# A change to a kernel

A Trainium2 kernel in raw Bass. Each change is traced through the code before it is run; then its result is given, and at the end why.

## The inputs

From the reference program:

~~~python
kernel_name = 'mk_gnn_preln_d4_gnn_r32_98f1df'
~~~

The reference program's inputs, by name, type and shape:

~~~text
x: float32 [50000, 64]
src: int32 [50000]
dst: int32 [50000]
edge_attr_64: float32 [50000, 64]
edge_weight: float32 [50000]
edge_weight1: float32 [50000, 1]
L0_gnn_W_f: float32 [192, 64]
L0_gnn_b_f: float32 [64]
L0_gnn_W_s: float32 [192, 64]
L0_gnn_b_s: float32 [64]
L1_gnn_W1: float32 [129, 64]
L1_gnn_b1: float32 [64]
L1_gnn_W2: float32 [64, 64]
L1_gnn_b2: float32 [64]
L2_gnn_W1l: float32 [64, 320]
L2_gnn_b1l: float32 [320]
L2_gnn_W1r: float32 [64, 320]
L2_gnn_b1r: float32 [320]
L2_gnn_att1: float32 [5, 64]
L2_gnn_bias1: float32 [64]
L2_gnn_W2l: float32 [64, 320]
L2_gnn_b2l: float32 [320]
L2_gnn_W2r: float32 [64, 320]
L2_gnn_b2r: float32 [320]
L2_gnn_att2: float32 [5, 64]
L2_gnn_bias2: float32 [64]
L2_gnn_Wfc: float32 [64, 64]
L2_gnn_bfc: float32 [64]
L3_gnn_W: float32 [64, 64]
L3_gnn_b: float32 [64]
L3_gnn_gamma: float32 [64]
L3_gnn_beta: float32 [64]
~~~

## The kernel

This version passes the check below. Parts that the changes do not touch are left out, as marked.

~~~python
from contextlib import ExitStack
import concourse.bass as bass
from concourse import mybir
F32 = mybir.dt.float32
BF16 = mybir.dt.bfloat16
I32 = mybir.dt.int32
ALU = mybir.AluOpType
ACT = mybir.ActivationFunctionType
AX = mybir.AxisListType
ds = bass.ds
P = 128
N = 50000
E = 50000
C = 64
H = 5
HC = H * C
TILES = 392
FULL = N // P
REST = N - FULL * P
BLK = 4
PAIRS = TILES // (2 * BLK)
# ... lines 22 to 24 left out
RINGS = 7
EXTRA = 200
RING = 4
CT = 98
# ... lines 29 to 37 left out
SLOPE = 0.2
BIG = 1.0e30
NQ = 5
STRIP = 32
# ... lines 42 to 48 left out
    def sem(self, name):
        self.sems.append(self.nc.alloc_semaphore(name))
        return self.sems[-1]
# ... lines 52 to 71 left out
        self.eng, self.sem, self.n = eng, sem, 0
# ... lines 73 to 76 left out
def build(nc, io, out):
    top = ExitStack()
    with top:
        def sb(name, shape, dt=F32, ctx=top):
            return ctx.enter_context(nc.sbuf_tensor(name, shape, dt))
# ... lines 82 to 86 left out
        hsT_d = dram("hsT_d", (2 * PAIRS, 2 * C, 2 * P))
# ... lines 88 to 97 left out
        src_i = sb("src_i", [P, TILES], I32)
        dst_i = sb("dst_i", [P, TILES], I32)
# ... lines 100 to 119 left out
        wcat = [sb(f"wcat{g}", [P, NQ, P]) for g in range(2)]
        bcat = [sb(f"bcat{g}", [P, 2, NQ]) for g in range(2)]
        acat = [sb(f"acat{g}", [P, NQ + 1, STRIP]) for g in range(2)]
# ... lines 123 to 152 left out
def setup(nc, io, S):
    acc, acc3, ident, ones, iota_n, iota_b = (S[k] for k in ("acc", "acc3", "ident", "ones", "iota_n", "iota_b"))
    dstf, rel, src_i, dst_i, gate = (S[k] for k in ("dstf", "rel", "src_i", "dst_i", "gate"))
    lo_i, extra_i, extra_n, extra_lo, eps, dst_d = (S[k] for k in ("lo_i", "extra_i", "extra_n", "extra_lo", "eps", "dst_d"))
    with Phase(nc) as ctx:
        def sb(name, shape, dt=F32):
            return ctx.enter_context(nc.sbuf_tensor(name, shape, dt))
        def sem(name):
            return ctx.sem((name))
# ... lines 162 to 166 left out
        lo, hi, more, upto, base = (sb(n, [1, TILES]) for n in ("lo", "hi", "more", "upto", "base"))
# ... lines 168 to 177 left out
        ends = ctx.enter_context(nc.psum_tensor("ends", [1, TILES], F32))
        lo_all = ctx.enter_context(nc.psum_tensor("lo_all", [P, TILES], F32))
        turned_col = ctx.enter_context(nc.psum_tensor("turned_col", [P, 2, 4], F32))
        counted = ctx.enter_context(nc.psum_tensor("counted", [P, 2, EXTRA], F32))
# ... lines 182 to 192 left out
        weights = []
# ... lines 194 to 196 left out
        for t, name in enumerate(("L0_gnn_W_f", "L0_gnn_W_s")):
            cols = slice(t * C, (t + 1) * C)
# ... lines 199 to 204 left out
        for half in range(2):
            at = slice(half * C, (half + 1) * C)
# ... lines 207 to 210 left out
        for g in range(2):
# ... lines 212 to 223 left out
            for s, side in enumerate("lr"):
                bias = w[f"L2_gnn_b{n}{side}"]
# ... lines 226 to 231 left out
            rows = att.rearrange("h (a c) -> a (h c)", a=1)
# ... lines 233 to 235 left out
            for to, h in enumerate((0, 1, 2, 3, 2, 3, 4, 4, 0, 1)):
                at = slice(3 * STRIP + to, 3 * STRIP + to + 1)
# ... lines 238 to 246 left out
        for half in range(2):
            at = slice(half * C, (half + 1) * C)
# ... lines 249 to 253 left out
        for half in range(2):
            at = slice(half * C, (half + 1) * C)
# ... lines 256 to 258 left out
        with nc.Block() as block:
# ... lines 260 to 299 left out
            def _(dve):
# ... lines 301 to 325 left out
                chain(nc.vector.tensor_copy(dst_i[:, :], clipped[:, :]))
# ... lines 327 to 333 left out
                chain(nc.vector.tensor_copy(hi_i[:, :], ends[:, :]))
# ... lines 335 to 371 left out
                dve.wait_ge(s_weights, 16 * len(weights))
# ... lines 373 to 388 left out
                for g in range(2):
                    low = S["wcat"][g][C:P]
                    chain(nc.vector.tensor_tensor(low[:, 3:5, :], low[:, 3:5, :], S["wl"][g][C:P, 0:2 * P].rearrange("p (q c) -> p q c", q=2), ALU.add))
                    chain(nc.vector.tensor_tensor(low[:, 2, C:P], low[:, 2, C:P], S["wl"][g][C:P, 2 * P:HC], ALU.add))
                    chain(nc.vector.tensor_tensor(S["bcat"][g][:, 0, :], S["bcat"][g][:, 0, :], S["bcat"][g][:, 1, :], ALU.add))
                    chain(nc.vector.tensor_scalar(S["bcat"][g][:, 0, :], S["bcat"][g][:, 0, :], 1.0 - SLOPE, None, ALU.mult))
                    chain(nc.vector.tensor_scalar(att_row[g][:, :], att_row[g][:, :], SLOPE, None, ALU.mult))
                    chain(nc.vector.tensor_tensor(att_row[g][:, :], att_row[g][:, :], S["wcat"][g][:, :, :].rearrange("p q c -> p (q c)"), ALU.mult))
                    heads = att_row[g][:, :].rearrange("p (h c) -> p h c", c=C)
                    for to, of in ((0, 0), (2, 8), (4, 2), (6, 4), (8, 6)):
                        chain(nc.vector.tensor_reduce(S["acat"][g][:, NQ, to:to + 2], heads[:, of:of + 2, :], AX.X, ALU.add))
# ... lines 400 to 402 left out
                    chain(nc.vector.tensor_scalar(S["lin_b"][g][:, :], S["lin_b"][g][:, :], SLOPE, None, ALU.mult))
            @block.tensor
            def _(pe):
# ... lines 406 to 413 left out
                nc.tensor.matmul(ends[:, :], ident[:, P - 1:P], clipped[:, :], start=True, stop=True).then_inc(s_ends, 1)
# ... lines 415 to 417 left out
                for c in range(4):
                    for n, row in enumerate((upto, hi)):
                        mm = nc.tensor.matmul(turned_col[0:CT, n, c:c + 1], row[0:1, c * CT:(c + 1) * CT], ones[0:1, 0:1], start=True, stop=True)
                mm.then_inc(s_ends, 1)
                pe.wait_ge(s_need, 4)
                for n, left in enumerate((None, wide_diff)):
                    for c in range(4):
                        mm = nc.tensor.matmul(counted[:, n, :], ones[0:CT, :] if left is None else left[:, c, :], passed[:, c, :],
                                              start=(c == 0), stop=(c == 3))
                mm.then_inc(s_ends, 1)
def node_pass(nc, S, layer):
    acc3, h_d, x_d, eps, deg_out = S["acc3"], S["h_d"], S["x_d"], S["eps"], S["deg_out"]
    groups = TILES // GRP
    with Phase(nc) as ctx:
        def sem(name):
            return ctx.sem((f"{name}{layer}"))
        def sb(name, shape):
            return [ctx.enter_context(nc.sbuf_tensor(f"{name}{layer}_{k}", shape, F32)) for k in range(2)]
# ... lines 436 to 447 left out
        with nc.Block() as block:
            @block.vector
            def _(dve):
# ... lines 451 to 455 left out
                def body(j, first):
                    for k in range(2):
                        x = acc3[:, ds((2 * j + k) * GRP, GRP), :]
                        nc.vector.tensor_reduce(mean[k][:, :], x, AX.X, ALU.add).then_inc(n_mean[k], 1)
                    for k in range(2):
                        x = acc3[:, ds((2 * j + k) * GRP, GRP), :]
# ... lines 462 to 475 left out
                    for k in range(2):
                        x = acc3[:, ds((2 * j + k) * GRP, GRP), :]
# ... lines 478 to 480 left out
                        if layer == 3:
# ... lines 482 to 485 left out
                            nc.vector.tensor_tensor(sq[k][:, :, :], h[k][:, :, :], bc(dsc[:, ds((2 * j + k) * GRP, GRP)]),
# ... lines 487 to 489 left out
            def _(act):
# ... lines 491 to 493 left out
                def body(j, first):
# ... lines 495 to 499 left out
                    for k in range(2):
# ... lines 501 to 503 left out
                        nc.scalar.activation(rstd[k][:, :], var[k][:, :], ACT.Sqrt, bias=eps[:, 0:1], scale=1.0 / C).then_inc(n_std[k], 1)
                    for k in range(2):
# ... lines 506 to 512 left out
                        nc.scalar.activation(h[k][:, :, :], xc[k][:, :, :], ACT.Relu).then_inc(n_h[k], 1)
                loop(act, groups // 2, body)
            @block.sync
            def _(sp):
                def body(j, first):
                    for k in range(2):
                        g = 2 * j + k
                        if layer == 3:
                            sp.wait_ge(n_add[k], j + 1)
                            sp.dma_start(x_rows[ds(g, 1)].rearrange("g p b c -> (g p) b c"), xs[k][:, :, :]).then_inc(n_out[k], 16)
                            sp.wait_ge(n_dg[k], j + 1)
                            sp.dma_start(h_rows[ds(g, 1)].rearrange("g p b c -> (g p) b c"), sq[k][:, :, :]).then_inc(n_out[k], 16)
                        else:
                            sp.wait_ge(n_h[k], j + 1)
                            sp.dma_start(h_rows[ds(g, 1)].rearrange("g p b c -> (g p) b c"), h[k][:, :, :]).then_inc(n_out[k], 16)
                            if layer == 2:
                                sp.dma_start(x_rows[ds(g, 1)].rearrange("g p b c -> (g p) b c"), acc3[:, ds(g * GRP, GRP), :]).then_inc(n_out[k], 16)
# ... lines 530 to 540 left out
class NodeSums:
    def __init__(self, nc, S, ctx, name, width, more=None):
        self.nc, self.S, self.width, self.more = nc, S, width, more
        self.sums_to = S["acc_h"] if width == C + H else S["acc3"]
        self.hots = [ctx.enter_context(nc.sbuf_tensor(f"hot_{name}_{k}", [P, BLK, WIN * P], F32)) for k in range(2)]
        self.parts = [ctx.enter_context(nc.psum_tensor(f"part_{name}_{k}", [P, 2, WIN, MOVED], F32)) for k in range(2)]
        self.apart, self.hot_ready, self.summed, self.added = (ctx.sem(f"{n}_{name}") for n in ("apart", "hot_ready", "summed", "added"))
    def hot(self, act, n, k):
        need(act, self.summed, BLK * (n - 1))
        for t in range(BLK):
            ins = self.nc.scalar.activation(self.hots[k][:, t, :], self.S["iota_n"][:, :], ACT.Abs, scale=-1.0,
                                            bias=self.S["rel"][:, ds(n * BLK + t, 1)])
        ins.then_inc(self.apart, 1)
        act.wait_ge(self.apart, n + 1)
        self.nc.scalar.activation(self.hots[k][:, :, :], self.hots[k][:, :, :], ACT.Relu, scale=-1.0, bias=1.0).then_inc(self.hot_ready, 1)
    def multiply(self, pe, n, k, m):
        need(pe, self.hot_ready, n + 1)
        for t in range(BLK):
            if t % 2 == 0:
                need(pe, self.added, BLK * (n - 1) + t + 2)
            for w in range(WIN):
                mm = self.nc.tensor.matmul(self.parts[t // 2][:, t % 2, w, :], self.hots[k][:, t, w * P:(w + 1) * P], m[:, t, :],
                                           start=True, stop=True)
            if t % 2:
                mm.then_inc(self.summed, 2)
    def windows(self, dve, n):
        return self.nc.values_load_multi_w_load_instructions(self.S["lo_i"][0:1, ds(n * BLK, BLK)], engines=(dve.engine,),
                                                             min_val=0, max_val=TILES - 1)[1]
    def add(self, dve, n, los):
        for t in range(BLK):
            if t % 2 == 0:
                dve.wait_ge(self.summed, BLK * n + t + 2)
            need(dve, self.added, BLK * n + t)
            part = self.parts[t // 2]
            x = self.sums_to[:, ds(los[t], WIN), :]
            ins = self.nc.vector.tensor_tensor(x, x, part[:, t % 2, :, 0:x.shape[2]], ALU.add)
            if self.more is not None:
# ... lines 578 to 591 stand in the diff
    m_rows = m_d.rearrange("(g b p) c -> g p b c", p=P, b=BLK)
    LAST_E = E - (NB - 1) * BLK * P
    with Phase(nc) as ctx:
        name = "e0"
        def sem(n):
            return ctx.sem(f"{n}_{name}")
        def ring(n, shape, count=RINGS):
            return [ctx.enter_context(nc.sbuf_tensor(f"{n}_{name}_{k}", shape, F32)) for k in range(count)]
        def ps(n, shape, count=2):
            return [ctx.enter_context(nc.psum_tensor(f"{n}_{name}_{k}", shape, F32)) for k in range(count)]
        z, att, m = ring("z", [P, BLK, 2 * C]), ring("att", [P, BLK, C]), ring("m", [P, BLK, MOVED])
        zT, aT = ring("zT", [P, BLK * P], 2), ring("aT", [P, 2 * P], 2)
        ef, sg, ab, ln = (ring(n, [P, BLK, C], 2) for n in ("ef", "sg", "ab", "ln"))
        zTp, aTp, pre = ps("zTp", [P, BLK * P], 1)[0], ps("aTp", [P, 2 * P], 1)[0], ps("pre", [P, 2, 4, 2 * C])
        sums = NodeSums(nc, S, ctx, name, C)
        gathered, att_in, m_out = ([sem(f"{n}_{k}_") for k in range(RINGS)] for n in ("gathered", "att_in", "m_out"))
        z_used, zT_ready, att_used, aT_ready, pre_ready, m_ready = (
            sem(n) for n in ("z_used", "zT_ready", "att_used", "aT_ready", "pre_ready", "m_ready"))
        f_step, s_step, sg_ready, soft_ready, s_blank = (sem(n) for n in ("f_step", "s_step", "sg_ready", "soft_ready", "s_blank"))
        def by_half(x):
            return x[:, :, :].rearrange("p (q h) c -> p h q c", h=2)
        with nc.Block() as block:
            @block.gpsimd
            def _(pool):
                gather_rows(nc, S, pool, h_d, (S["src_i"], S["dst_i"]), z, z_used, gathered)
            @block.sync
            def _(sp):
                def load(n, u):
                    k = u % RINGS
                    need(sp, att_used, n - RINGS + 1)
                    sp.dma_start(att[k][:, :, :], io["edge_attr_64"][ds(n * BLK * P, BLK * P), :].rearrange("(b p) c -> p b c", p=P)).then_inc(att_in[k], 32)
# ... lines 623 to 627 left out
                def store(n, u):
                    sp.wait_ge(m_ready, n + 1)
                    sp.dma_start(m_rows[ds(n, 1)].rearrange("g p b c -> (g p) b c")[:, :, 0:C], m[u % RINGS][:, :, 0:C]).then_inc(m_out[u % RINGS], 16)
# ... lines 631 to 647 left out
            def _(pe):
                def turn(n, u, i):
                    k = u % RINGS
                    pe.wait_ge(gathered[k], 32 * BLK * (2 * i + u // RINGS + 1))
# ... lines 652 to 654 left out
                    tr.then_inc(z_used, 1)
# ... lines 656 to 660 left out
                def project(n, u):
# ... lines 662 to 667 left out
                    for half in range(2):
                        nc.tensor.matmul(pre[k][:, half, 0:2, :].rearrange("p q c -> p (q c)"), S["ones3"][:, :], S["bias3"][:, :], start=True, stop=False,
                                         skip_group_check=True)
                    for t in range(BLK):
                        nc.tensor.matmul(pre[k][:, t % 2, t // 2, :], zT[k][:, t * P:(t + 1) * P], S["w0"][:, :], start=False, stop=False,
                                         skip_group_check=True)
                    for t in range(BLK):
                        rows, q = slice(t % 2 * C, (t % 2 + 1) * C), t // 2
                        mm = nc.tensor.matmul(pre[k][:, t % 2, q, :], aT[k][rows, q * P:(q + 1) * P], S["w0a"][rows, :], start=False, stop=True,
                                              skip_group_check=True)
                    mm.then_inc(pre_ready, 1)
# ... lines 679 to 690 left out
            def _(act):
                def copies(n, u):
                    k = u % 2
                    act.wait_ge(z_used, n + 1)
                    need(act, pre_ready, n - 1)
                    nc.scalar.copy(zT[k][:, :], zTp[:, :]).then_inc(zT_ready, 1)
                    act.wait_ge(att_used, n + 1)
                    nc.scalar.copy(aT[k][:, :], aTp[:, :]).then_inc(aT_ready, 1)
                def gates(n, u):
# ... lines 700 to 703 left out
                    nc.scalar.activation(by_half(ef[k]), pre[k][:, :, 0:2, 0:C], ACT.Exp, scale=-1.0).then_inc(f_step, 1)
                    act.wait_ge(s_step, 2 * n + 1)
                    nc.scalar.activation(ab[k][:, :, :], ab[k][:, :, :], ACT.Exp, scale=-1.0).then_inc(s_step, 1)
                    act.wait_ge(f_step, 2 * n + 1)
                    nc.scalar.activation(ef[k][:, :, :], ef[k][:, :, :], ACT.Ln, bias=1.0).then_inc(f_step, 1)
                    act.wait_ge(s_step, 2 * n + 2)
                    nc.scalar.activation(ln[k][:, :, :], ab[k][:, :, :], ACT.Ln, bias=1.0).then_inc(sg_ready, 1)
                    act.wait_ge(f_step, 2 * n + 2)
                    for t in range(BLK):
                        nc.scalar.activation(sg[k][:, t, :], ef[k][:, t, :], ACT.Exp, scale=-1.0,
                                             bias=S["gate"][:, ds(n * BLK + t, 1)]).then_inc(sg_ready, 1)
# ... lines 715 to 724 left out
            def _(dve):
# ... lines 726 to 729 left out
                def message(n, u):
                    k = u % 2
                    dve.wait_ge(sg_ready, (BLK + 1) * n + 1)
                    for half in range(2):
                        part = by_half(ln[k])[:, half]
                        nc.vector.scalar_tensor_tensor(out=part, in0=pre[k][:, half, 0:2, C:2 * C], scalar=0.0, in1=part,
# ... lines 736 to 753 left out
def plain_edges(nc, io, S):
# ... lines 755 to 758 left out
    with Phase(nc) as ctx:
        name = "e1"
        def sem(n):
            return ctx.sem(f"{n}_{name}")
        def ring(n, shape, count=RINGS, dt=F32):
            return [ctx.enter_context(nc.sbuf_tensor(f"{n}_{name}_{k}", shape, dt)) for k in range(count)]
        def one(n, shape, dt=F32):
            return ring(n, shape, 1, dt)[0]
        def ps(n, shape, count=2):
            return [ctx.enter_context(nc.psum_tensor(f"{n}_{name}_{k}", shape, F32)) for k in range(count)]
        z, m, aux = ring("z", [P, BLK, 2 * C]), ring("m", [P, BLK, MOVED]), ring("aux", [2, 2 * P])
        zT, uT = ring("zT", [P, BLK * P], 2), ring("uT", [P, 2 * P], 2)
        zTp, uTp, mp, count = ps("zTp", [P, BLK * P]), ps("uTp", [P, 2 * P]), ps("mp", [P, BLK, C], 1)[0], ps("count", [P, TILES], 1)[0]
        sums = NodeSums(nc, S, ctx, name, WIDTH, S["deg_in"])
# ... lines 773 to 775 left out
        gathered, aux_in, m_out = ([sem(f"{n}_{k}_") for k in range(RINGS)] for n in ("gathered", "aux_in", "m_out"))
        z_used, zT_ready, u_ready, uT_ready, mp_ready, m_ready, lo_hi, counted = (
            sem(n) for n in ("z_used", "zT_ready", "u_ready", "uT_ready", "mp_ready", "m_ready", "lo_hi", "counted"))
        s_blank, s_pre, s_zero = sem("s_blank"), sem("s_pre"), sem("s_zero")
        with nc.Block() as block:
            @block.gpsimd
            def _(pool):
                gather_rows(nc, S, pool, h_d, (S["src_i"], S["dst_i"]), z, z_used, gathered)
            @block.sync
            def _(sp):
                ew = io["edge_weight1"].rearrange("n a -> a n")
                def load(n, u):
                    k = u % RINGS
                    need(sp, u_ready, n - RINGS + 1)
                    sp.dma_start(aux[k][:, :], io["edge_weight1"][ds(n * BLK * P, BLK * P), :].rearrange("(h e) a -> h (e a)", h=2)).then_inc(aux_in[k], 32)
# ... lines 791 to 795 left out
                def store(n, u):
                    sp.wait_ge(m_ready, n + 1)
                    sp.dma_start(m_rows[ds(n, 1)].rearrange("g p b c -> (g p) b c")[:, :, 0:WIDTH], m[u % RINGS][:, :, 0:WIDTH]).then_inc(m_out[u % RINGS], 16)
# ... lines 799 to 815 left out
            def _(pe):
                def turn(n, u, i):
                    k = u % RINGS
                    pe.wait_ge(gathered[k], 32 * BLK * (2 * i + u // RINGS + 1))
# ... lines 820 to 822 left out
                    tr.then_inc(z_used, 1)
                def second(n, u):
                    pe.wait_ge(uT_ready, n + 1)
                    need(pe, m_ready, n)
                    for q in range(2):
                        mm = nc.tensor.matmul(mp[:, :, :].rearrange("p (h q) c -> p q h c", h=2)[:, q], uT[u % 2][:, q * P:(q + 1) * P], S["w1b"][:, :],
                                              start=True, stop=True)
                    mm.then_inc(mp_ready, 1)
                def degrees(n, u):
                    pe.wait_ge(lo_hi, n + 1)
                    for t in range(BLK):
                        mm = nc.tensor.matmul(count[:, :], hot_lo[u % 2][:, t, :], hot_hi[u % 2][:, t, :],
                                              start=(isinstance(n, int) and n == 0 and t == 0), stop=False, skip_group_check=True)
                    mm.then_inc(counted, 1)
# ... lines 837 to 839 left out
                def first_layer(n, u, i):
# ... lines 841 to 845 left out
                    for half in range(2):
                        mm = nc.tensor.matmul(uTp[u % 2][half * C:(half + 1) * C, :], S["w1"][:, :], zT[u % 2][:, half * 2 * P:(half + 1) * 2 * P],
                                              start=False, stop=True, skip_group_check=True)
                    mm.then_inc(u_ready, 1)
# ... lines 850 to 866 left out
            def _(act):
                def body(n, u, i):
                    k = u % 2
                    act.wait_ge(z_used, n + 1)
                    need(act, u_ready, n - 1)
                    nc.scalar.copy(zT[k][:, :], zTp[k][:, :]).then_inc(zT_ready, 1)
# ... lines 873 to 876 left out
                    nc.scalar.activation(uT[k][:, :], uTp[k][:, :], ACT.Relu, bias=S["b1"][:, 0:1]).then_inc(uT_ready, 1)
# ... lines 878 to 880 left out
            def _(dve):
# ... lines 882 to 888 left out
                nc.vector.tensor_single_scalar(lo[:, :], S["src_i"][:, :], P - 1, ALU.bitwise_and).then_inc(s_pre, 1)
                nc.vector.tensor_single_scalar(hi[:, :], S["src_i"][:, :], 7, ALU.logical_shift_right).then_inc(s_pre, 1)
# ... lines 891 to 895 left out
                def digits(n, u):
                    need(dve, counted, n - 1)
                    for t in range(BLK):
                        at = ds(n * BLK + t, 1)
                        nc.vector.tensor_scalar(hot_lo[u % 2][:, t, :], S["iota_n"][:, 0:P], lof[:, at], None, ALU.is_equal)
                        ins = nc.vector.tensor_scalar(hot_hi[u % 2][:, t, :], S["iota_b"][:, :], hif[:, at], None, ALU.is_equal)
# ... lines 902 to 920 left out
def copied_edges(nc, S):
    m_rows = S["m_d"].rearrange("(g b p) c -> g p b c", p=P, b=BLK)
    with Phase(nc) as ctx:
        name = "e3"
        z = [ctx.enter_context(nc.sbuf_tensor(f"z_{name}_{k}", [P, BLK, MOVED], F32)) for k in range(RINGS)]
        sums = NodeSums(nc, S, ctx, name, C)
        gathered, stored = ([ctx.sem(f"{n}_{name}_{k}") for k in range(RINGS)] for n in ("gathered", "stored"))
        s_clear = ctx.sem(f"s_clear_{name}")
        with nc.Block() as block:
            @block.gpsimd
            def _(pool):
                for n in range(NB):
# ... lines 933 to 936 left out
                    for t in range(BLK):
                        nc.gpsimd.indirect_dma_start(
                            out=z[k][:, t, 0:C], out_offset=None, in_=S["h_d"][:, :],
                            in_offset=bass.IndirectOffsetOnAxis(ap=S["src_i"][:, n * BLK + t:n * BLK + t + 1], axis=0)).then_inc(gathered[k], 16)
            @block.sync
            def _(sp):
                def body(n, u, i):
                    k = u % RINGS
                    sp.wait_ge(gathered[k], 16 * BLK * (2 * i + u // RINGS + 1))
                    sp.dma_start(m_rows[ds(n, 1)].rearrange("g p b c -> (g p) b c")[:, :, 0:C], z[k][:, :, 0:C]).then_inc(stored[k], 16)
# ... lines 947 to 950 left out
            def _(pe):
                pe.wait_ge(s_clear, 1)
                def body(n, u, i):
                    pe.wait_ge(gathered[u % RINGS], 16 * BLK * (2 * i + u // RINGS + 1))
# ... lines 955 to 970 left out
def extra_pass(nc, S, which):
    m_d = S["m_d"]
    sums_to = S["acc_h"] if which in (2, 3) else S["acc3"]
    more = S["deg_in"] if which == 1 else None
    width = {0: C, 1: C + 1, 2: C + H, 3: C + H, 4: C}[which]
    with Phase(nc) as ctx:
        name = f"r{which}"
        m = [ctx.enter_context(nc.sbuf_tensor(f"m_{name}_{k}", [P, width], F32)) for k in range(RING)]
        at = [ctx.enter_context(nc.sbuf_tensor(f"at_{name}_{k}", [P, 1], F32)) for k in range(RING)]
        hot = [ctx.enter_context(nc.sbuf_tensor(f"hot_{name}_{k}", [P, WIN * P], F32)) for k in range(RING)]
        part = [ctx.enter_context(nc.psum_tensor(f"part_{name}_{k}", [P, WIN, width], F32)) for k in range(RING)]
# ... lines 982 to 988 left out
        def load(eng, row, i):
            return nc.values_load_multi_w_load_instructions(S["extra_i"][0:1, row, ds(i * RING - RING, RING)], engines=(eng.engine,),
                                                            min_val=0, max_val=TILES - 1)[1]
        with nc.Block() as block:
            @block.sync
            def _(sp):
                for k in range(RING):
                    sp.sem_inc(summed[k], 1)
                def body(i):
                    a = load(sp, 0, i)
                    for k in range(RING):
                        sp.wait_ge(summed[k], i)
                        sp.dma_start(m[k][:, :], m_rows[ds(a[k], 1), :, 0:width].rearrange("a p c -> (a p) c")).then_inc(m_in[k], 16)
                all_turns(sp, body)
            @block.tensor
            def _(pe):
                def body(i):
                    for k in range(RING):
# ... lines 1007 to 1009 left out
                        for w in range(WIN):
                            mm = nc.tensor.matmul(part[k][:, w, :], hot[k][:, w * P:(w + 1) * P], m[k][:, :], start=True, stop=True)
                        mm.then_inc(summed[k], 1)
                all_turns(pe, body)
            @block.vector
            def _(dve):
                for k in range(RING):
                    dve.sem_inc(added[k], 1)
                def body(i):
                    a, b = load(dve, 0, i), load(dve, 1, i)
                    for k in range(RING):
                        nc.vector.tensor_tensor(at[k][:, :], S["dstf"][:, ds(a[k], 1)], S["extra_lo"][:, ds(i * RING - RING + k, 1)],
                                                ALU.subtract).then_inc(at_ready[k], 1)
                    for k in range(RING):
                        dve.wait_ge(at_ready[k], i)
                        nc.vector.tensor_scalar(hot[k][:, :], S["iota_n"][:, :], at[k][:, 0:1], None, ALU.is_equal).then_inc(hot_ready[k], 1)
                    for k in range(RING):
                        dve.wait_ge(summed[k], i + 1)
                        if k > 0:
                            dve.wait_ge(added[k - 1], i + 1)
                        x = sums_to[:, ds(b[k], WIN), :]
                        ins = nc.vector.tensor_tensor(x, x, part[k][:, :, 0:x.shape[2]], ALU.add)
                        if more is not None:
                            y = more[:, ds(b[k], WIN), :]
                            ins = nc.vector.tensor_tensor(y, y, part[k][:, :, C:width], ALU.add)
                        ins.then_inc(added[k], 1)
                    dve.wait_ge(added[RING - 1], i + 1)
                all_turns(dve, body)
def attention_logits(nc, S, g):
    table = S["h_d"] if g == 0 else S["g_d"]
    ident, wcat, bcat, acat, lin_b = (S["ident"], *(S[n][g] for n in ("wcat", "bcat", "acat", "lin_b")))
    with Phase(nc) as ctx:
        name = f"l{g}"
        def sems(n, count=2):
            return [ctx.sem((f"{n}_{name}_{k}")) for k in range(count)]
        def sb(n, shape, count=2):
            return [ctx.enter_context(nc.sbuf_tensor(f"{n}_{name}_{k}", shape, F32)) for k in range(count)]
        z, zT, logit = sb("z", [P, BLK, P], RINGS), sb("zT", [P, BLK * P]), sb("logit", [P, BLK * P])
        leak = sb("leak", [P, NQ, BLK * P])
        zTp = [ctx.enter_context(nc.psum_tensor(f"zTp_{name}_{k}", [P, BLK * P], F32)) for k in range(2)]
        tp = [ctx.enter_context(nc.psum_tensor(f"tp_{name}_{q}", [P, BLK * P], F32)) for q in range(NQ)]
        alp = ctx.enter_context(nc.psum_tensor(f"alp_{name}", [P, BLK * P], F32))
# ... lines 1052 to 1068 stand in the diff
                        sp.dma_start(S["al_d"][at:at + rows, ds(n * BLK * P, BLK * P)],
                                     logit[k][strip * STRIP:strip * STRIP + rows, :]).then_inc(al_out[k], 16)
                def body(n, u, i):
# ... lines 1072 to 1077 stand in the diff
                    sp.wait_ge(hs_out[k], 32 * (NB // 2))
                    sp.wait_ge(al_out[k], 64 * (NB // 2))
            @block.tensor
            def _(pe):
                def contract(n, k):
                    pe.wait_ge(leak_ready, NQ * (n + 1))
# ... lines 1084 to 1091 stand in the diff
                    need(pe, zT_ready, n - 1)
                    for t in range(BLK):
                        tr = nc.tensor.transpose(zTp[u % 2][:, t * P:(t + 1) * P], z[u % RINGS][:, t, :], ident[:, :])
# ... lines 1095 to 1108 stand in the diff
            def _(act):
                def body(n, u, i):
                    need(act, alp_ready, n - 1)
                    for q in range(NQ):
                        act.wait_ge(t_ready, NQ * n + q + 1)
                        nc.scalar.activation(leak[u % 2][:, q, :], tp[q][:, :], ACT.Relu, bias=bcat[:, 0, q:q + 1],
                                             scale=1.0 - SLOPE).then_inc(leak_ready, 1)
                blocks(act, body)
            @block.vector
            def _(dve):
                def take_logits(n, k, turns):
                    dve.wait_ge(alp_ready, n + 1)
                    need(dve, al_out[k], 64 * turns)
                    nc.vector.tensor_scalar(logit[k][:, :], alp[:, :], lin_b[:, 0:1], None, ALU.add).then_inc(logit_ready, 1)
                def body(n, u, i):
                    k = u % 2
                    dve.wait_ge(z_used, n + 1)
                    need(dve, alp_ready, n - 1)
                    need(dve, hs_out[k], 32 * (UN // 2 * i + u // 2))
                    nc.vector.tensor_copy(zT[k][:, :], zTp[k][:, :]).then_inc(zT_ready, 1)
                    if has(n, 1):
                        take_logits(n - 1, 1 - k, UN // 2 * i + (u - 1) // 2)
                blocks(dve, body)
                take_logits(NB - 1, 1, NB // 2 - 1)
def softmax_stats(nc, S, g):
    acc, al, als, ident, ones, dst_d = S["acc"], S["al"], S["als"], S["ident"], S["ones"], S["dst_d"]
    R, W, T, G = SP_ROWS, SCAN_W, SCAN_T, SCAN_G
    with Phase(nc) as ctx:
        name = f"s{g}"
        views = [acc[0:R, k * W:(k + 1) * W] for k in range(12)]
        lg, ls, prev, nxt, fwd, bwd, pen_f, pen_b, mx, own, tot, gap = views
        dst_own, dst_prev, dst_next = own.bitcast(I32), prev.bitcast(I32), nxt.bitcast(I32)
        def sb(n, shape):
            return ctx.enter_context(nc.sbuf_tensor(f"{n}_{name}", shape, F32))
        flag = sb("flag", [R, 2])
        carry = sb("carry", [R, 2])
        row = sb("row", [1, 4, R])
        pt = [ctx.enter_context(nc.psum_tensor(f"pt_{name}_{k}", [P, 4, P], F32)) for k in range(4)]
        prow = ctx.enter_context(nc.psum_tensor(f"prow_{name}", [1, 4, P], F32))
        pcol = ctx.enter_context(nc.psum_tensor(f"pcol_{name}", [P, 2], F32))
# ... lines 1149 to 1153 left out
        with nc.Block() as block:
            @block.sync
            def _(sp):
# ... lines 1157 to 1159 left out
                for part, (e, x) in enumerate(((lg, ls), (mx, pen_f))):
                    for to, h, at in ((e, 0, 0), (e, 2, 4), (e, 4, 6), (x, 0, 8), (x, 2, 2), (x, 4, 7)):
                        count = 1 if h == 4 else 2
                        sp.dma_start(to[h * T:(h + count) * T, :],
                                     S["al_d"][part * 2 * H + at:part * 2 * H + at + count, :].rearrange("h (t e) -> (h t) e", e=W)).then_inc(s_in, 16)
            @block.tensor
            def _(pe):
                for turn in range(2):
# ... lines 1168 to 1173 left out
                    for n in range(2):
                        mm = nc.tensor.matmul(pcol[0:R, n:n + 1], row[0:1, n, :], ones[0:1, 0:1], start=True, stop=True)
                    mm.then_inc(s_q, 1)
# ... lines 1177 to 1191 left out
            def _(dve):
# ... lines 1193 to 1204 left out
                def both_ways(data, gain_f, gain_b, op0, op1, start, turn):
                    rev = slice(None, None, -1)
# ... lines 1207 to 1215 left out
                    ends = row[0:1, 0:4, :].rearrange("a n (h t) -> a n h t", t=T)
                    chain(nc.vector.memset(ends[:, 2, :, 0:1], start))
                    chain(nc.vector.memset(ends[:, 3, :, T - 1:T], start))
# ... lines 1219 to 1223 left out
                    chain(nc.vector.memset(ends[:, 0, :, 0:1], start))
                    chain(nc.vector.memset(ends[:, 1, :, T - 1:T], start))
# ... lines 1226 to 1254 left out
def attention_messages(nc, S, g):
# ... lines 1256 to 1259 left out
    with Phase(nc) as ctx:
        name = f"m{g}"
        def sem(n):
            return ctx.sem(f"{n}_{name}")
        def ring(n, shape, count=RINGS):
            return [ctx.enter_context(nc.sbuf_tensor(f"{n}_{name}_{k}", shape, F32)) for k in range(count)]
        hs, m = ring("hs", [P, 2 * P]), ring("m", [P, BLK, MOVED])
        prod, half_sum = ring("prod", [P, BLK, HC], 2), ring("half_sum", [P, BLK, 2, C], 2)
        xl = [ctx.enter_context(nc.psum_tensor(f"xl_{name}_{t}", [P, 2, 512], F32)) for t in range(3)]
        sums = NodeSums(nc, S, ctx, name, C + H)
# ... lines 1270 to 1274 left out
        with nc.Block() as block:
            @block.sync
            def _(sp):
                def load(n, u):
                    need(sp, xl_ready, 2 * (n - RINGS + 1))
                    sp.dma_start(hs[u % RINGS][:, :], S["hsT_d"][ds(n, 1)].rearrange("g c e -> (g c) e")).then_inc(hs_in[u % RINGS], 16)
                def store(n, u):
                    sp.wait_ge(m_ready, n + 1)
                    sp.wait_ge(als_in, n + 1)
                    sp.dma_start(m_rows[ds(n, 1), :, :, 0:C + H].rearrange("g p b c -> (g p) b c"), m[u % RINGS][:, :, 0:C + H]).then_inc(m_out[u % RINGS], 16)
# ... lines 1285 to 1294 left out
            def _(pe):
                def project(n, u):
                    for q in range(2):
                        need(pe, weighted, 2 * n if q else 2 * n - 3)
                        for half in range(2):
                            rows = slice(half * C, (half + 1) * C)
                            mm = nc.tensor.matmul(xl[slot(u, q)][:, half, 0:HC], hs[u % RINGS][rows, q * P:(q + 1) * P], wl[rows, :], start=True, stop=True)
                        mm.then_inc(xl_ready, 1)
# ... lines 1303 to 1317 left out
            def _(act):
                def body(n, u, i):
# ... lines 1320 to 1322 left out
                    nc.scalar.copy(m[u % RINGS][:, :, C:C + H], als[:, ds(n * BLK, BLK), :]).then_inc(als_in, 1)
                blocks(act, body)
            @block.vector
            def _(dve):
                nc.vector.memset(S["acc"][:, 0:HALF], 0.0).then_inc(s_clear, 1)
                dve.wait_ge(s_clear, 2)
                def weigh(n, u):
# ... lines 1330 to 1332 left out
                    for q in range(2):
                        dve.wait_ge(xl_ready, 2 * n + q + 1)
                        nc.vector.tensor_tensor(heads[:, 2 * q:2 * q + 2], xl[slot(u, q)][:, :, 0:HC].rearrange("p t (h c) -> p t h c", h=H),
                                                wide(al[:, ds(n * BLK + 2 * q, 2), :], 3, C), ALU.mult).then_inc(weighted, 1)
# ... lines 1337 to 1362 left out
def attention_nodes(nc, S, g):
    acc3, acc_h, deg_in, ident = S["acc3"], S["acc_h"], S["deg_in"], S["ident"]
    table = S["h_d"] if g == 0 else S["g_d"]
    rows_in = table.rearrange("(g b p) c -> g p b c", p=P, b=BLK)
# ... lines 1367 to 1369 left out
    with Phase(nc) as ctx:
# ... lines 1371 to 1373 left out
        def sem(n):
            return ctx.sem(f"{n}_{name}")
        def sb(n, shape, count=2):
            return [ctx.enter_context(nc.sbuf_tensor(f"{n}_{name}_{k}", shape, F32)) for k in range(count)]
# ... lines 1378 to 1381 left out
        xl = [ctx.enter_context(nc.psum_tensor(f"xl_{name}_{t}", [P, 2, 512], F32)) for t in range(2)]
        gTp = ctx.enter_context(nc.psum_tensor(f"gTp_{name}", [P, 2 * P], F32))
        fcp = ctx.enter_context(nc.psum_tensor(f"fcp_{name}", [P, BLK, C], F32))
# ... lines 1385 to 1392 left out
        with nc.Block() as block:
# ... lines 1394 to 1414 left out
            def _(pe):
# ... lines 1416 to 1421 left out
                def project(n, k):
                    pe.wait_ge(hT_ready, n + 1)
                    for q in range(2):
                        need(pe, weighted, 2 * n + q - 1)
                        for half in range(2):
                            rows = slice(half * C, (half + 1) * C)
                            mm = nc.tensor.matmul(xl[q][:, half, 0:HC], hT[k][rows, q * P:(q + 1) * P], wl[rows, :], start=True, stop=True)
# ... lines 1429 to 1435 left out
                def last_layer(n, k):
                    pe.wait_ge(gT_ready, n + 1)
                    need(pe, x_done, n)
                    for q in range(2):
                        mm = nc.tensor.matmul(fcp[:, 2 * q:2 * q + 2, :].rearrange("p t c -> p (t c)"), gT[k][:, q * P:(q + 1) * P], wfc[:, :],
# ... lines 1441 to 1495 left out
            def _(dve):
# ... lines 1497 to 1500 left out
                def add_up(n, k):
# ... lines 1502 to 1512 left out
                    here = rest[k][:, :, :] if g == 0 else acc_h[:, ds(tiles, BLK), 0:C]
# ... lines 1514 to 1534 left out
def finish(nc, S, out):
# ... lines 1536 to 1542 left out
    with Phase(nc) as ctx:
# ... lines 1544 to 1546 left out
        def sem(n):
            return ctx.sem((f"{n}_{name}"))
        def sb(n, shape, count=2):
            return [ctx.enter_context(nc.sbuf_tensor(f"{n}_{name}_{k}", shape, F32)) for k in range(count)]
        def one(n, shape):
            return ctx.enter_context(nc.sbuf_tensor(f"{n}_{name}", shape, F32))
        din, fold = one("din", [P, TILES]), one("fold", [P, P])
        sums, squares = one("sums", [P, NB]), one("squares", [P, NB])
        col = one("col", [P, 8])
        total, mean, neg_mean, std, scale, shift, neg_scale, neg_shift = (col[:, i:i + 1] for i in range(8))
# ... lines 1557 to 1734 left out
~~~

## The check

Each version is built for the chip and then run in the instruction-level simulator with its race detector on. The run must end, and the outputs must be finite and agree with the reference within bounds. A version can fail by a data race, a semaphore race, a deadlock, NaN or inf, wrong values, a read of memory that it has not written, or a refusal by the build. The simulator fills memory that was never written with NaN and refuses most reads of bytes that still belong to an earlier tile.

## Change 1, to the kernel above

~~~diff
--- before.py
+++ after.py
@@ -578,14 +578,15 @@
                 y = self.more[:, ds(los[t], WIN), :]
                 ins = self.nc.vector.tensor_tensor(y, y, part[:, t % 2, :, C:self.width], ALU.add)
             ins.then_inc(self.added, 1)
-def gather_rows(nc, S, pool, table, ends, z, z_used, gathered, per_use=1):
+def gather_rows(nc, S, pool, table, ends, z, z_used, gathered, per_use=1, swapped=BLK):
     for n in range(NB):
         if n >= RINGS:
             pool.wait_ge(z_used, per_use * (n - RINGS + 1))
         for t in range(BLK):
             for side, idx in enumerate(ends):
+                at = side if t < swapped else 1 - side
                 nc.gpsimd.indirect_dma_start(
-                    out=z[n % RINGS][:, t, side * C:(side + 1) * C], out_offset=None, in_=table[:, :],
+                    out=z[n % RINGS][:, t, at * C:(at + 1) * C], out_offset=None, in_=table[:, :],
                     in_offset=bass.IndirectOffsetOnAxis(ap=idx[:, n * BLK + t:n * BLK + t + 1], axis=0)).then_inc(gathered[n % RINGS], 16)
 def gated_edges(nc, io, S):
     h_d, m_d, ident = S["h_d"], S["m_d"], S["ident"]
@@ -1052,17 +1053,20 @@
         gathered, hs_out, al_out = sems("gathered", RINGS), sems("hs_out"), sems("al_out")
         z_used, zT_ready, t_ready, leak_ready, alp_ready, logit_ready = (
             ctx.sem(f"{n}_{name}") for n in ("z_used", "zT_ready", "t_ready", "leak_ready", "alp_ready", "logit_ready"))
+        wswap, aswap = sb("wswap", [P, NQ, P], 1)[0], sb("aswap", [P, STRIP], 1)[0]
+        weights, sides = (wcat, wswap), (slice(0, 2 * P), slice(2 * P, 4 * P))
+        swapped = ctx.sem(f"swapped_{name}")
         with nc.Block() as block:
             @block.gpsimd
             def _(pool):
-                gather_rows(nc, S, pool, table, (S["src_i"], S["dst_i"]), z, z_used, gathered)
+                gather_rows(nc, S, pool, table, (S["src_i"], S["dst_i"]), z, z_used, gathered, swapped=BLK // 2)
             @block.sync
             def _(sp):
                 def store_rows(n, k):
                     sp.wait_ge(zT_ready, n + 1)
-                    for half in range(2):
-                        sp.dma_start(S["hsT_d"][ds(n, 1), half * C:(half + 1) * C, :].rearrange("g c (p e) -> (g c) p e", e=P),
-                                     zT[k][0:C, :].rearrange("c (p h e) -> c h p e", h=2, e=P)[:, half]).then_inc(hs_out[k], 16)
+                    for p in range(2):
+                        sp.dma_start(S["hsT_d"][ds(n, 1), :, p * P:(p + 1) * P].rearrange("g (h c) e -> (g c) h e", h=2),
+                                     zT[k][p * C:(p + 1) * C, p * 2 * P:(p + 1) * 2 * P].rearrange("c (h e) -> c h e", e=P)).then_inc(hs_out[k], 16)
                 def store_logits(n, k):
                     sp.wait_ge(logit_ready, n + 1)
                     for strip, at, rows in STRIP_ROWS:
@@ -1072,6 +1076,10 @@
                     store_rows(n, u % 2)
                     if has(n, 1):
                         store_logits(n - 1, (u + 1) % 2)
+                for half in range(2):
+                    here, there = slice(half * C, (half + 1) * C), slice((1 - half) * C, (2 - half) * C)
+                    sp.dma_start(wswap[here, :, :], wcat[there, :, :]).then_inc(swapped, 16)
+                    sp.dma_start(aswap[here, :], acat[there, NQ, :]).then_inc(swapped, 16)
                 blocks(sp, body)
                 store_logits(NB - 1, 1)
                 for k in range(2):
@@ -1084,8 +1092,11 @@
                     need(pe, logit_ready, n)
                     for q in STRIP_ORDER:
                         at = STRIP_OF[q] * STRIP
-                        mm = nc.tensor.matmul(alp[at:at + STRIP, :], acat[:, q, :], zT[k][:, :] if q == NQ else leak[k][:, q, :],
-                                              start=(q in (0, 1, 2, NQ)), stop=(q not in (0, 2)))
+                        if q == NQ:
+                            for cols, left in zip(sides, (acat[:, NQ, :], aswap[:, :])):
+                                nc.tensor.matmul(alp[at:at + STRIP, cols], left, zT[k][:, cols], start=True, stop=True)
+                        else:
+                            mm = nc.tensor.matmul(alp[at:at + STRIP, :], acat[:, q, :], leak[k][:, q, :], start=(q in (0, 1, 2)), stop=(q not in (0, 2)))
                     mm.then_inc(alp_ready, 1)
                 def turn(n, u, i):
                     pe.wait_ge(gathered[u % RINGS], 32 * BLK * (2 * i + u // RINGS + 1))
@@ -1095,14 +1106,21 @@
                     tr.then_inc(z_used, 1)
                 def project(n, k):
                     pe.wait_ge(zT_ready, n + 1)
-                    for q in range(NQ):
-                        rows = slice(0, P) if q < 3 else slice(C, P)
-                        nc.tensor.matmul(tp[q][:, :], wcat[rows, q, :], zT[k][rows, :], start=True, stop=True).then_inc(t_ready, 1)
+                    for q in range(3):
+                        for left, cols in zip(weights, sides):
+                            mm = nc.tensor.matmul(tp[q][:, cols], left[:, q, :], zT[k][:, cols], start=True, stop=True)
+                        mm.then_inc(t_ready, 1)
+                    for q, p in ((3, 0), (4, 1), (3, 1), (4, 0)):
+                        rows = slice((1 - p) * C, (2 - p) * C)
+                        mm = nc.tensor.matmul(tp[q][:, sides[p]], weights[p][rows, q, :], zT[k][rows, sides[p]], start=True, stop=True)
+                        if p == 4 - q:
+                            mm.then_inc(t_ready, 1)
                 def body(n, u, i):
                     turn(n, u, i)
                     if has(n, 1):
                         contract(n - 1, (u + 1) % 2)
                     project(n, u % 2)
+                pe.wait_ge(swapped, 64)
                 blocks(pe, body)
                 contract(NB - 1, 1)
             @block.scalar
~~~

### Trace

1. The hunks in order.
 - `gather_rows` gains `swapped=BLK`; column block `at` replaces `side` in the write to z.
 - `attention_logits` adds SBUF `wswap` [128, 5, 128] and `aswap` [128, 32], tuples `weights` and `sides`, and semaphore `swapped`.
 - Its gather is called with `swapped=BLK // 2`.
 - `store_rows` splits its two DMAs by p instead of by half.
 - SP issues four SBUF copies before the loop, each adding 16 to `swapped`.
 - `contract` splits the q == NQ matmul into two column halves and no longer assigns `mm` there.
 - `project` splits q 0..2 by columns, and runs q 3, 4 as four matmuls on different row halves into banks tp[3] and tp[4].
 - PE waits for `swapped` at 64 before its loop.

2. Gather. With the default 4, t = 0..3 are all `< swapped`, so `at = side`; the e0 and e1 callers are unchanged. With 2: t = 0, 1 put src in columns 0:64 and dst in 64:128; t = 2, 3 put src in 64:128 and dst in 0:64. All 128 columns of each t are written by 8 DMAs per block, 128 counts, matching `32 * BLK * (...)`. After the transpose, zT[:, 0:256] holds src in rows 0:64 and dst in rows 64:128; zT[:, 256:512] holds the reverse.

3. Does hsT_d keep its layout? Old: hsT[h*64+c, p*128+e] = zT[c, (2p+h)*128+e]. New, p = 0: source rows 0:64, columns 0:256, viewed (h e), goes to row h*64+c, column e; tiles 0 and 1, src rows. p = 1: source rows 64:128, columns 256:512, goes to columns 128:256; tiles 2 and 3, whose src is in rows 64:128. Same result. The two destinations are disjoint column ranges and cover all 256. The SBUF side takes its partitions from dim 0 only, as the Trainium skill's SBUF page demands, with h and e steps inside the row. In the DRAM view `(g c) h e`, g has size 1, so merging it with c loses nothing. Shapes match at [64, 2, 128].

4. Counts on `hs_out[k]`: two DMAs of 16 per block, 32 as before. DVE's `need(dve, hs_out[k], 32 * (UN // 2 * i + u // 2))` asks for all earlier stores of that slot, so rewriting zT[k] waits for both. The final wait `32 * (NB // 2)` matches.

5. The swap copies. `half` = 0: wswap[0:64] from wcat[64:128], aswap[0:64] from acat[64:128, NQ]. `half` = 1 fills 64:128 from 0:64. All of both buffers is written. Is the semaphore sound with four DMAs sharing it? The DMA page says an intermediate value does not tell which data landed; PE waits for 64, the whole sum of 4 x 16, so all four are complete. Nothing else adds to it and there is one wait. SP issues the copies before `blocks(sp, body)`, with no wait in front of them, so no cycle forms. The sources wcat and acat are prepared in `setup`, an earlier phase, and in this phase are only read. The old matmuls already read these tables at phase start; the Phase body itself is left out.

6. Projection for q = 0..2. First matmul: wcat[:, q] with zT[:, 0:256]. Second: wswap[:, q] with zT[:, 256:512]. The sum over rows in the swapped half is wcat[64:128] times dst (rows 0:64) plus wcat[0:64] times src (rows 64:128): the old value. Both use start and stop. The second `start` clears bits over the bank, not data, and neither half is accumulated later, so the first half survives. The increment is on the second; matmuls complete in program order by the TensorE page.

7. Projection for q = 3, 4, which needs dst only. p = 0 takes rows 64:128 of wcat and zT columns 0:256: dst. p = 1 takes rows 0:64 of wswap, which are wcat[64:128], and zT columns 256:512: dst. Both operands start on the same partition. Increments: (3,0) no, since 0 != 1; (4,1) no, since 1 != 0; (3,1) yes; (4,0) yes. So q 3 is announced fourth and q 4 fifth, as ACT's `NQ * n + q + 1` expects. Each increment follows both halves of its bank.

8. Do two row tiles collide in one bank? The PSUM page warns that simultaneous TensorE writes from different row tiles to one bank and quadrant raise a collision. (3,0) uses the high rows into tp[3]; (3,1) uses the low rows into tp[3]. Between them is (4,1), on the low rows, 256 columns like (3,0). (3,1) must stream behind (4,1) through the same rows, and (3,0) started no later than (4,1) and ends no later. For tp[4], (4,1) low and (4,0) high are separated by (3,1); (4,0) starts no earlier than (3,1), which begins after (4,1) has streamed. The pairs that overlap, (3,0) with (4,1) and (3,1) with (4,0), are in different banks. The order avoids the overlap. A stricter checker that ignores this chain remains a residual risk.

9. Reuse of tp. `contract(n-1)` waits for `leak_ready` at 5n before `project(n)`, so ACT has read all five banks of block n-1. For n = 0 there is no earlier reader. This still holds.

10. `contract`. For NQ, acat[:, NQ] acts on columns 0:256 and aswap on 256:512, giving the old sums. The start set (0, 1, 2, NQ) has four members for four strips, so NQ has its own 32-partition strip, as `3 * STRIP + to` in setup suggests. Its second `start` clears only that quadrant's bits, and q 3 and 4 accumulate elsewhere. Their start and stop flags equal the old ones.

11. Which matmul carries `alp_ready`? `mm` is now the last non-NQ matmul. If NQ stood last in `STRIP_ORDER`, the increment would precede the NQ writes and DVE could read alp early. `STRIP_ORDER` is left out. The accumulating q 3 and 4 must follow 0 and 2, so an order that ends on one of them fits the printed flags, but is not proved. With it, the increment covers NQ, and DVE's `need(dve, alp_ready, n - 1)` protects zT as before.

12. Space. New bytes per partition are 2560 + 128 = 2688. PSUM stays at 2 + 5 + 1 = 8 banks. This phase's rings are 14336 + 4096 + 4096 + 20480 = 43008, to 45696 after. `gated_edges` has z 14336, att 7168, zT 4096, aT 2048, four double buffers 8192, plus m and the one-hots, which together exceed that. Growth is small. One more semaphore makes 20 here, below that phase's count.

13. Forecast. No certain fault was found; layout, weights and counts agree. The riskiest new accesses are the two row tiles in tp[3] and tp[4], closed by the order `((3, 0), (4, 1), (3, 1), (4, 0))`. The remaining doubt is the unseen `STRIP_ORDER`, whose failure would be a data race on alp. The version is expected to pass.

Verdict before the run: it passes the check (chance of passing: 82 in 100).

### Result

The version failed with a data race.

~~~text
PsumBankConflict: PSUM bank conflict (core 0): PE WRITE(tp_l0_3) and the earlier PE WRITE(tp_l0_3) both use PSUM bank 5, partitions 0-31, and nothing orders them: the earlier instruction is PE instruction #4500 and engine PE is only synchronized with PE instructions through #4493. PSUM collision: two Tensor Engine matmuls from different row tiles (stationary operands at SBUF partitions 64 and 0, tiling mode 64x128) write the same PSUM bank quadrant (partitions 0-127 and 0-127) without ordering. The PE array runs different row tiles of one tiling mode concurrently; on trn2 this is NRT error 1004 (PSUM_COLLISION) at 4 or more fp32 columns per matmul and silently wrong sums at 1-2 columns.
Prior Instruction I-21051 :  PE Matmult out=[dt.float32@tp_l0_3_set:[[512, 128], [1, 256]]] in=[dt.float32@zT_l0_0_set+32768:[[512, 64], [1, 256]], dt.float32@wcat0_set+41344:[[640, 64], [1, 128]]] start_tensor_calc=True stop_tensor_calc=True tile_size=(64, 128) tile_position=(64, 0) 
Current Instruction I-21053 :  PE Matmult out=[dt.float32@tp_l0_3_set+256:[[512, 128], [1, 256]]] in=[dt.float32@zT_l0_0_set+256:[[512, 64], [1, 256]], dt.float32@wswap_l0_0_set+384:[[640, 64], [1, 128]]] start_tensor_calc=True stop_tensor_calc=True tile_size=(64, 128) tile_position=(0, 0)  update:S[t_ready_l0]++1
~~~

## Trying a fix

The prior instruction I-21051 is (3, 0): wcat and zT at partition 64, tp[3] columns 0:256. I-21053 is (3, 1): wswap at partition 0, columns 256:512 of bank 5. The two row tiles, mode 64x128, share that bank without ordering. PE is synchronized only through #4493; six matmuls for q 0..2 fit #4494 to #4499 and (3, 0) is #4500. The change's loop `for q, p in ((3, 0), (4, 1), (3, 1), (4, 0))` set this off; step 8 took queue order for a wait. tp[4] has the same slip with (4, 1) and (4, 0). A repair must make PE wait for the first pair's completion before the second pair. PSUM has no spare bank, and dst lies in different rows on each side. Separately, `contract` should signal its last matmul whatever `STRIP_ORDER` is.

~~~diff
--- before.py
+++ after.py
@@ -1057,4 +1057,5 @@
         weights, sides = (wcat, wswap), (slice(0, 2 * P), slice(2 * P, 4 * P))
         swapped = ctx.sem(f"swapped_{name}")
+        crossed = ctx.sem(f"crossed_{name}")
         with nc.Block() as block:
             @block.gpsimd
@@ -1095,5 +1096,5 @@
                         if q == NQ:
                             for cols, left in zip(sides, (acat[:, NQ, :], aswap[:, :])):
-                                nc.tensor.matmul(alp[at:at + STRIP, cols], left, zT[k][:, cols], start=True, stop=True)
+                                mm = nc.tensor.matmul(alp[at:at + STRIP, cols], left, zT[k][:, cols], start=True, stop=True)
                         else:
                             mm = nc.tensor.matmul(alp[at:at + STRIP, :], acat[:, q, :], leak[k][:, q, :], start=(q in (0, 1, 2)), stop=(q not in (0, 2)))
@@ -1112,8 +1113,9 @@
                         mm.then_inc(t_ready, 1)
                     for q, p in ((3, 0), (4, 1), (3, 1), (4, 0)):
+                        if (q, p) == (3, 1):
+                            pe.wait_ge(crossed, 2 * (n + 1))
                         rows = slice((1 - p) * C, (2 - p) * C)
                         mm = nc.tensor.matmul(tp[q][:, sides[p]], weights[p][rows, q, :], zT[k][rows, sides[p]], start=True, stop=True)
-                        if p == 4 - q:
-                            mm.then_inc(t_ready, 1)
+                        mm.then_inc(t_ready if p == 4 - q else crossed, 1)
                 def body(n, u, i):
                     turn(n, u, i)
~~~

Matmuls (3, 0) and (4, 1) each add 1 to crossed, so block n waits for 2 * (n + 1) before either bank changes row tile. The next block's increments follow that wait, and leak_ready orders its first pair after this block's second. Announcements on t_ready stay five per block, q 3 before q 4. One semaphore is added, no memory. The remaining risk is a fault in contract or store_rows that the first message hid; it looks small. Chance of passing: 87 in 100.

The patched version passed the check.

The pass confirms the added wait; the patched version was not run on a chip. It cures the fault in both `tp[3]` and `tp[4]`, and gives up the overlap between the first pair and the second. "A repair must make PE wait" is too strong: with `tp[3]` kept for one row tile and `tp[4]` for the other, and ACT reading the columns to match once all writes to a bank are done, PE needs no added wait. No run tested the `mm =` hunk alone.

## Why change 1 failed

The deciding rule is on the PSUM page of the Trainium skill: two TensorE writes from different row tiles may not reach one bank × quadrant at once, and software has to order them. Before the change `rows = slice(0, P) if q < 3 else slice(C, P)` gave each bank one row tile per block. The page measured the hazard on trn2, so harm to a chip is likely, though this sequence was not run there.

The trace in hindsight. Step 8 went wrong. It found the exact pair and cited the page, then closed the matter with "The order avoids the overlap". It assumed that (4, 1), on the same rows as (3, 1), delays that matmul until (3, 0) has finished writing. The TensorE page gives starts and ends in program order, with overlap between row tiles, and lets the drain of one matmul overlap the fill of the next. That order is not a wait for completed writes. What the step set aside as "a residual risk" was the fault. Step 13 carries the error on where it calls the two row tiles "closed by the order".

Step 12 miscounts the semaphores: 7 + 2 + 2 + 6 + 1 = 18, not 20. This has no effect on the result. The doubt in step 11 about `STRIP_ORDER` does not touch the patched version, because it assigns `mm` in the NQ branch as well and so signals its last matmul for any order.

To carry over. When a change splits a matmul over different SBUF row halves, list the row tile of every write to each PSUM bank and quadrant. Writes from two row tiles of one tiling mode to one bank × quadrant need a wait for completion or an explicit drain between them, or separate banks; disjoint columns or an intervening matmul do not count as ordering.
